# A change to a kernel

A Trainium2 kernel in raw Bass. Each change is traced through the code before it is run; then its result is given, and at the end why.

## The inputs

From the reference program:

~~~python
kernel_name = 'mk_vit_tower_cls_d1_tok_img512_r4_086c2f'
~~~

The reference program's inputs, by name, type and shape:

~~~text
x: float32 [64, 2, 104, 104]
cls_tok: float32 [1, 1, 128]
L0_tok_gamma: float32 [10, 104, 104]
L0_tok_beta: float32 [10, 104, 104]
L0_tok_W: float32 [128, 10, 8, 8]
L0_tok_b: float32 [128]
L0_attn_Wq: float32 [128, 128]
L0_attn_Wk: float32 [128, 128]
L0_attn_Wv: float32 [128, 128]
L0_attn_memory0: float32 [128, 128]
L0_ffn_W: float32 [7, 160, 160]
L0_ffn_b: float32 [7, 160]
~~~

## The kernel

This version passes the check below. Parts that the changes do not touch are left out, as marked.

~~~python
from contextlib import ExitStack
import concourse.bass as bass
from concourse import mybir
F32 = mybir.dt.float32
F32R = mybir.dt.float32r
ALU = mybir.AluOpType
ACT = mybir.ActivationFunctionType
AX = mybir.AxisListType
P = 128
B = 64
E = 128
S = 104
HALF = 4
N = S // (2 * HALF)
PATCHES = N * N
SHIFTS = 5
LR = 0.01
LN_EPS = 1e-5
TOK_EPS = 1e-7
PIXELS = 2 * SHIFTS * S * S
TILES = (PATCHES + 1) // 2
PER_GROUP = 4
GROUPS = (TILES + PER_GROUP - 1) // PER_GROUP
TOKENS = 2 * PER_GROUP
COLS = TOKENS * B
EARLY = 5
LEAD = 2
START = -LEAD * PER_GROUP
CONV_END = 71
ROW_SLOTS = 4
ROW = (N + N + 1) * B
RING = 2 * N
G_SLOTS = 10
VALUE_SLOTS = 8
STATE_SLOTS = 8
H_SLOTS = 5
H2_SLOTS = 6
OUT_SLOTS = 6
PRODUCTS = 3
TERM_ROWS = PRODUCTS * TOKENS * 2
STAT_CHUNKS = [(0, 16), (16, 16), (32, 20), (52, 16), (68, 16), (84, 12), (96, 8)]
STATS = [(0, 4, "mid", 3), (100, 4, "mid", 3), (0, 4, "edge", 2), (100, 4, "edge", 2),
         (4, 48, "edge", 3), (52, 44, "edge", 3), (96, 4, "edge", 3)] + [(4 * q, 4, "mid", 5) for q in range(1, 25)]
WQ, WK, WV, MEM, IDENT, SAME = range(6)
def tokens_of(g):
    return range(TOKENS * g, min(TOKENS * g + TOKENS, PATCHES))
def tiles_of(g):
    return range(PER_GROUP * g, min(PER_GROUP * g + PER_GROUP, TILES))
TOP, BOTTOM = 3, 1
LAST_ROW = N * (N - 1)
# ... lines 51 to 64 left out
def conv_items(g):
    return [(g, s, a, n) for s in range(SHIFTS) for a, n in pieces(g, s)]
LATE_ITEMS = [item for g in range(EARLY, GROUPS) for item in conv_items(g)]
LATE_COST = [n for _, _, _, n in LATE_ITEMS]
FIRST = (2, 2, 1, 1, 1, 1, 1, 1)
def late_item_step(i):
    if i < sum(FIRST):
        return START + next(k for k in range(len(FIRST)) if i < sum(FIRST[:k + 1]))
    return int(sum(LATE_COST[sum(FIRST):i]) / sum(LATE_COST[sum(FIRST):]) * CONV_END)
ITEM_STEPS = [late_item_step(i) for i in range(len(LATE_ITEMS))]
GROUP_STEP = {g: max(st for (gi, _, _, _), st in zip(LATE_ITEMS, ITEM_STEPS) if gi == g) for g in range(EARLY, GROUPS)}
def last_group_of_row(r):
    return (N * r + N - 1) // TOKENS
TAIL = PER_GROUP * (GROUPS - 4)
BACK = 4
def sum_step(t):
    return t - t % PER_GROUP + 1 + t % PER_GROUP // 2
def add_step(g):
    return PER_GROUP * g + 2 * PER_GROUP - 1
def affine_step(g):
    return add_step(g) + 1 + PER_GROUP
def finish_step(t):
    return affine_step(t // PER_GROUP) + 1 + t % PER_GROUP
LAST = GROUPS - 2
LAST_TILES = range(PER_GROUP * LAST, TILES)
EARLY_ROWS = 4
BY_SCALAR = ((2, 4), (3, 4), (4, 3), (4, 4))
ROW_4_TOKENS = {-7: (3, 0, 5), -6: (3, 5, 4), -4: (3, 9, 4), -3: (4, 0, 4), -2: (4, 4, 4), -1: (4, 8, 5)}
EARLY_TOKENS = TOKENS * EARLY
CORNER = 3 * N
def pool_scales(r, s):
    return SHIFTS * (r - 1) + s + 1 - len([at for at in BY_SCALAR if at <= (r, s)])
FIRST_SCALES = (-7, -5, -4, -3, -2)
def scale_step(r, s):
    if r == EARLY_ROWS:
        return FIRST_SCALES[s]
    g = last_group_of_row(r - 2)
    steps = [st for (gi, si, _, _), st in zip(LATE_ITEMS, ITEM_STEPS) if gi == g and si == s]
    return 1 + max(steps)
LATE_SCALES = [(r, s, scale_step(r, s)) for r in range(EARLY_ROWS, N) for s in range(SHIFTS)
               if (r, s) not in BY_SCALAR + ((N - 1, BOTTOM + 1),)]
def tower(nc, x_rows, x_windows, first_offsets, first_gamma, gamma, beta, weight, top_weight, last_row, smalls, bias, owners, cls_tok,
          out, parked):
    with ExitStack() as ctx:
        def sb(name, shape, dtype=F32):
            return ctx.enter_context(nc.sbuf_tensor(name, shape, dtype))
        def pb(name):
            return ctx.enter_context(nc.psum_tensor(name, [P, 512], F32))
        def sem(name):
            return ctx.enter_context(nc.semaphore(name))
# ... lines 115 to 164 left out
        last_var = sb("last_var", [P, PER_GROUP + 1])
# ... lines 166 to 175 left out
        conv_ps = [pb("conv0"), pb("conv1")]
        turn_ps = pb("turn")
        vr_ps = pb("vr_ps")
        first_ps = pb("first_ps")
        out_ps = pb("outs")
        dve_ps = pb("dve")
        second_ps = pb("second_ps")
# ... lines 183 to 241 left out
        g_ready = sem("g_ready")
# ... lines 243 to 253 left out
        vr_ready = sem("vr_ready")
        cls_state_done = sem("cls_state_done")
        first_done = sem("first_done")
        second_done = sem("second_done")
        state_ready = sem("state_ready")
        out_done = sem("out_done")
        h2_ready = sem("h2_ready")
        ln2_stats_ready = sem("ln2_stats_ready")
        ln2_mv_ready = sem("ln2_mv_ready")
# ... lines 263 to 266 left out
        last_three_ready = sem("last_three_ready")
        out_scaled = sem("out_scaled")
        pool_h2_ready = sem("pool_h2_ready")
        last_stored = sem("last_stored")
        def tile_no(t):
            return t + 2
        def states_to(t):
            return 1 + 2 * (t + 1)
        def gain_of(t):
            return ln2_gain[:, ln2_col(t):ln2_col(t) + 1]
        def shift_of(t):
            return ln2_shift[:, ln2_col(t):ln2_col(t) + 1]
        def out_bank(g):
            return {LAST - 1: turn_ps, LAST: conv_ps[0], LAST + 1: vr_ps}.get(g, out_ps)
        def turn_bank(g):
            return turn_ps if g <= LAST else conv_ps[0]
        def vr_bank(t):
            if t in (1, 3):
                return second_ps
            return conv_ps[1] if t >= TAIL + PER_GROUP and t % 2 == 0 else vr_ps
        def rho_of(t):
            return last_rstd[:, t - LAST_TILES[0]:t - LAST_TILES[0] + 1] if t in LAST_TILES else rstd[
                :, t // PER_GROUP, t % PER_GROUP:t % PER_GROUP + 1]
        def high_of(g):
            return last_high[:] if g > LAST else g_high[:, g % 2, 0:len(tiles_of(g)) * E]
        def low_of(g):
            return last_low[:] if g > LAST else g_low[:, g % 2, 0:len(tiles_of(g)) * E]
        def ln2_tiles(g):
            return LAST_TILES if g == LAST else tiles_of(g)
        def ln2_part(buf, g):
            return buf[:, g + BACK, PER_GROUP:PER_GROUP + len(ln2_tiles(g)) + (g == 0)]
        def banks_of(t):
            g = t // PER_GROUP
            if g == LAST - 1:
                return turn_ps, conv_ps[0]
            return (conv_ps[1], None) if g > LAST else (first_ps, second_ps)
        def ln2_col(t):
            return t if t < PER_GROUP else t + 1
        def ln2_cols(g):
            return ln2_col(ln2_tiles(g)[0]), ln2_col(ln2_tiles(g)[-1]) + (2 if g == 0 else 1)
        def last_cols(part):
            return (ln2_col(LAST_TILES[0]), ln2_col(LAST_TILES[3])) if part == 0 else (ln2_col(LAST_TILES[3]), ln2_col(TILES - 1) + 1)
        def last_part(buf, part):
            at = PER_GROUP + 3 * part
            return buf[:, LAST + BACK, at:at + 3 - part]
        def wait_scaled(eng, s, a, n):
            last = (a + n - 1) // N
            if a // N == 0:
                eng.wait_ge(scaled_first, s + 1)
            if a + n - 1 == CORNER:
                eng.wait_ge(corner_scaled, s + 1)
                last -= 1
            if (last, s) in BY_SCALAR:
                eng.wait_ge(scaled_by_scalar, BY_SCALAR.index((last, s)) + 1)
            elif last > 0:
                eng.wait_ge(scaled_rows, pool_scales(last, s))
        def wait_group(eng, g):
            if g < EARLY:
                eng.wait_ge(g_whole, g + 1)
            else:
                eng.wait_ge(g_ready, g + 1)
        def tile_of(buf, slots, t):
            at = (t % PER_GROUP) * E
            return buf[t // PER_GROUP % slots][:, at:at + E]
        def scale_shift(eng, r, s):
            offsets = (r if s < 3 else r - 1) % ROW_SLOTS
            right = N + (s - 1) % 2
            window = rows[:, r % ROW_SLOTS, 0:N] if s == 0 else rows[:, offsets, right:right + N]
            skip = 1 if r * N == CORNER else 0
            gains = gam_first[:, s] if r == 0 else gam[:, s, r * N + skip:r * N + N]
            if (r, s) == (N - 1, BOTTOM):
                gains = bottom[:, E:E + N]
            at = r % 2 * N
            return eng.tensor_tensor(scaled[:, s, at + skip:at + N], window[:, skip:N],
                                     gains.unsqueeze(2).to_broadcast([P, N - skip, B]), ALU.mult)
# ... lines 342 to 344 left out
            def load_row(r):
                if r >= ROW_SLOTS:
                    sp.wait_ge(scaled_rows, pool_scales(r - 3, SHIFTS - 1))
                    sp.wait_ge(scaled_by_scalar, len([at for at in BY_SCALAR if at[0] <= r - 3]))
                    if r - 3 >= CORNER // N:
                        sp.wait_ge(corner_scaled, SHIFTS)
                sp.dma_start(rows[:, r % ROW_SLOTS], x_windows[:, r]).then_inc(row_in[r % ROW_SLOTS], 16)
            def load_images(i):
                row, count = STAT_CHUNKS[i]
                sp.dma_start(images[:, row:row + count], x_rows[:, row:row + count]).then_inc(images_in[i], 16)
            def store(g):
                sp.wait_ge(result_ready, g + 1)
                count = len(tiles_of(g))
                block_of = result[g % OUT_SLOTS].rearrange("p (k e) -> p k e", e=E)
                for half in range(2):
                    sp.dma_start(out[:, bass.ds(1 + TOKENS * g + half, count, 2)],
                                 block_of[half * B:half * B + B, 0:count]).then_inc(stored[g % OUT_SLOTS], 16)
# ... lines 362 to 415 left out
        def _(pe):
            def conv(item):
                g, s, a, n = item
                if s == 0 and a == tokens_of(g)[0] and g >= 2:
                    pe.wait_ge(g_ready, g - 1)
                wait_scaled(pe, s, a, n)
                at, first = (a - tokens_of(g)[0]) * B, s == 0 and a == tokens_of(g)[0]
# ... lines 423 to 438 left out
            def conv_shifts(g, a, z):
                for item in conv_items(g):
                    if a <= item[1] < z:
                        conv(item)
            def late_conv(t, half):
                share = [i for i, st in enumerate(ITEM_STEPS) if st == t]
                mid = (len(share) + 1) // 2
                for i in share[:mid] if half == 0 else share[mid:]:
                    conv(LATE_ITEMS[i])
            def early(g):
                if g > 0:
                    pe.wait_ge(g_whole, g)
                    pe.wait_ge(h_ready, g)
                pe.matmul(turn_ps[:, 0:COLS], terms[:, g], own_scales[:], start=True, stop=True).then_inc(early_terms, 1)
            def turn(g):
                wait_group(pe, g)
                if 0 < g <= LAST:
                    pe.wait_ge(h_ready, g)
                for i in range(len(tiles_of(g))):
                    last = pe.transpose(turn_bank(g)[:, i * E:i * E + E], g_t[:, g % G_SLOTS, i * E:i * E + E],
                                        small[:, IDENT])
                last.then_inc(turned, 1)
            def vr(t):
                g, at = t // PER_GROUP, (t % PER_GROUP) * E
                pe.wait_ge(low_ready, g + 1)
                pe.wait_ge(vr_ready, tile_no(t) - (2 if t >= TAIL + PER_GROUP or 0 < t < PER_GROUP else 1))
                for i, (x, w) in enumerate(((low_of(g), w_high), (high_of(g), w_low), (high_of(g), w_high))):
                    last = pe.matmul(vr_bank(t)[:, 0:2 * E], x[:, at:at + E], w[:], start=(i == 0), stop=(i == 2))
                last.then_inc(vr_done, 1)
            def products(g):
                tiles = tiles_of(g)
                pe.wait_ge(vr_ready, tile_no(tiles[-1]))
                for t in tiles:
                    at, slot = (t % PER_GROUP) * E, t % VALUE_SLOTS
                    first_bank, second_bank = banks_of(t)
                    first = pe.matmul(first_bank[:, at:at + E], values[0:B, slot, 0], values[0:B, slot, 1], start=True,
                                      stop=True, skip_group_check=True)
                    if t < TILES - 1:
                        second = pe.matmul(second_bank[:, at:at + E], values[B:P, slot, 0], values[B:P, slot, 1], start=True,
                                           stop=True, skip_group_check=True)
                first.then_inc(first_done, len(tiles))
                if tiles[-1] < TILES - 1:
                    second.then_inc(second_done, len(tiles))
            def reads(g):
                tiles = tiles_of(g)
                for t in tiles:
                    at = (t % PER_GROUP) * E
                    pe.wait_ge(state_ready, min(states_to(t), states_to(TILES - 1) - 1))
                    for half in range(2 if t < TILES - 1 else 1):
                        a = half * B
                        last = pe.matmul(out_bank(g)[a:a + B, at:at + E], g_t[:, g % G_SLOTS, at + a:at + a + B],
                                         state[:, t % STATE_SLOTS, half], start=True, stop=True, skip_group_check=True)
                last.then_inc(out_done, len(tiles))
            def step(t):
                g, i = t // PER_GROUP, t % PER_GROUP
                if t == START:
                    late_conv(t, 0)
                if i == 0 and g + LEAD < GROUPS:
                    turn(g + LEAD)
                if t > START:
                    late_conv(t, 0)
                if t + PER_GROUP >= 0:
                    vr(t + PER_GROUP)
                if t == TAIL - 1:
                    turn(LAST)
                if i == 1 and g + LEAD + 1 < EARLY:
                    early(g + LEAD + 1)
                late_conv(t, 1)
                if i == 0 and g >= 0:
                    if g > 0:
                        pe.wait_ge(state_ready, states_to(t - 1))
                    products(g)
                    if g > 0:
                        pe.wait_ge(h2_ready, tile_no(t - PER_GROUP - 1))
                        reads(g - 1)
            def tail():
                g = TAIL // PER_GROUP
                pe.wait_ge(state_ready, states_to(TAIL - 1))
                products(g)
                turn(LAST + 1)
                vr(TAIL + 4)
                vr(TAIL + 5)
                pe.wait_ge(h2_ready, tile_no(TAIL - PER_GROUP - 1))
                reads(g - 1)
                vr(TAIL + 6)
                vr(TAIL + 7)
                pe.wait_ge(h_ready, GROUPS)
                products(g + 1)
                vr(TAIL + 8)
                vr(TAIL + 9)
                pe.wait_ge(out_scaled, PER_GROUP)
                reads(g)
                vr(TAIL + 10)
                vr(TAIL + 11)
                pe.wait_ge(state_ready, states_to(TAIL + 3))
                products(LAST)
                vr(TAIL + 12)
                products(LAST + 1)
                pe.wait_ge(state_ready, states_to(TAIL + 7))
                reads(g + 1)
                reads(LAST)
                reads(LAST + 1)
            pe.wait_ge(weight_in, 16)
            conv_shifts(0, 0, SHIFTS)
            pe.wait_ge(small_in, 16)
            pe.wait_ge(gamma_in, 16)
            pe.wait_ge(beta_in, 16)
            pe.wait_ge(ones_ready, 1)
            pe.wait_ge(owners_in, 32)
            for blk, ps in enumerate((turn_ps, second_ps)):
                count = P if blk == 0 else PATCHES - P
                for kind, table in enumerate((bet, gam)):
# ... lines 551 to 558 left out
            pe.wait_ge(centered, 3)
            pe.matmul(out_ps[:, 0:E], wk_c[:], wq_c[:], start=True, stop=True, skip_group_check=True)
            pe.matmul(out_ps[:, E:2 * E], center[:], small[:, WV], start=True, stop=True,
                      skip_group_check=True).then_inc(products_done, 1)
            pe.matmul(first_ps[:, 0:E], wq_c[:], small[:, MEM], start=True, stop=False, skip_group_check=True)
            conv_shifts(1, 0, SHIFTS)
            pe.wait_ge(cls_t_ready, 1)
            pe.wait_ge(w_vr_ready, 2)
            pe.matmul(vr_ps[:, 0:2 * E], cls_t[:], w_vr[:], start=True, stop=True).then_inc(vr_done, 1)
            pe.wait_ge(table_low_ready, 2)
            pe.wait_ge(picks_ready, 2)
# ... lines 570 to 595 left out
            conv_shifts(EARLY - 1, 4, SHIFTS)
            pe.wait_ge(state_ready, 1)
            pe.matmul(out_ps[:, 0:E], cls_t[:], state[:, STATE_SLOTS - 1, 1], start=True,
                      stop=True).then_inc(out_done, 1)
# ... lines 600 to 603 left out
        def _(act):
            def group_out(g):
                cols = len(tokens_of(g)) * B
                if g < EARLY:
                    act.wait_ge(conv_step, SHIFTS * (g + 1))
                else:
                    act.wait_ge(group_done, g - EARLY + 1)
                if g >= G_SLOTS:
                    act.wait_ge(out_done, tile_no(tiles_of(g - G_SLOTS)[-1]))
                act.copy(g_t[:, g % G_SLOTS, 0:cols], conv_ps[g % 2][:, 0:cols]).then_inc(g_ready, 1)
            def scale_token(t, s):
                r, j = t // N, t % N
                window = rows[:, r % ROW_SLOTS, j] if s == 0 else rows[
                    :, (r if s < 3 else r - 1) % ROW_SLOTS, N + (s - 1) % 2 + j]
                return act.activation(scaled[:, s, t % RING], window, ACT.Identity, scale=gam[:, s, t:t + 1])
            def scale_here(r, s):
                for j in range(1 if r * N == CORNER else 0, N):
                    last = scale_part(r, s, j)
                last.then_inc(scaled_by_scalar, 1)
            def scale_part(r, s, j):
                act.wait_ge(row_in[r % ROW_SLOTS], 16 * (r // ROW_SLOTS + 1))
                act.wait_ge(gamma_in, 16)
                act.wait_ge(conv_step, SHIFTS * last_group_of_row(r - 2) + s + 1)
                return scale_token(r * N + j, s)
            def high(g):
                wait_group(act, g)
                if 2 <= g <= LAST:
                    act.wait_ge(vr_done, tile_no(tiles_of(g - 2)[-1]))
                act.copy(high_of(g), g_t[:, g % G_SLOTS, 0:len(tiles_of(g)) * E]).then_inc(high_ready, 1)
            def rows_out(g):
                act.wait_ge(turned, g + 1)
                if g >= H_SLOTS:
                    act.wait_ge(h2_ready, tile_no(tiles_of(g - H_SLOTS)[-1]))
                cols = len(tiles_of(g)) * E
                act.activation(h[g % H_SLOTS][:, 0:cols], turn_bank(g)[:, 0:cols], ACT.Identity,
                               scale=moments[:, 4:5]).then_inc(h_ready, 1)
            def values_out(t):
                act.wait_ge(vr_done, tile_no(t))
                act.wait_ge(rho_ready, min(t // PER_GROUP, LAST) + 2)
                act.activation(values[:, t % VALUE_SLOTS].rearrange("p a e -> p (a e)"), vr_bank(t)[:, 0:2 * E], ACT.Identity,
                               scale=rho_of(t)).then_inc(vr_ready, 1)
            def finish(t):
                g = t // PER_GROUP
                act.wait_ge(ln2_affine_ready, LAST + 2 if t in LAST_TILES[3:] else min(g, LAST) + 1)
                if t == tiles_of(g)[0] and g >= OUT_SLOTS:
                    act.wait_ge(stored[g % OUT_SLOTS], 32 * (g // OUT_SLOTS))
                return act.activation(tile_of(result, OUT_SLOTS, t), tile_of(h2, H2_SLOTS, t), ACT.Identity,
                                      scale=gain_of(t), bias=shift_of(t))
            def finish_next(t):
                last = finish(t)
                if t % PER_GROUP == PER_GROUP - 1:
                    last.then_inc(result_ready, 1)
            def out_copy(t):
                g, at = t // PER_GROUP, (t % PER_GROUP) * E
                act.wait_ge(out_done, tile_no(tiles_of(g)[-1]))
                act.activation(tile_of(h2, H2_SLOTS, t), out_bank(g)[:, at:at + E], ACT.Identity,
                               scale=rho_of(t)).then_inc(out_scaled, 1)
            def finish_cls():
                act.wait_ge(ln2_affine_ready, 1)
                act.activation(cls_result[:], cls_h2[:], ACT.Identity, scale=ln2_gain[:, PER_GROUP:PER_GROUP + 1],
                               bias=ln2_shift[:, PER_GROUP:PER_GROUP + 1])
            def step(t):
                g, i = t // PER_GROUP, t % PER_GROUP
                if i == 0 and g + LEAD < GROUPS:
                    high(g + LEAD)
                if t < 0 and i == 0:
                    rows_out(g + LEAD)
                if t + PER_GROUP >= 0:
                    values_out(t + PER_GROUP)
                if t >= 0 and i == 0 and g + LEAD < GROUPS:
                    rows_out(g + LEAD)
                if t in ROW_4_TOKENS:
                    s, first, count = ROW_4_TOKENS[t]
# ... lines 677 to 680 left out
                if t == finish_step(0):
                    finish_cls()
                for k in range(TILES):
                    if finish_step(k) == t < TAIL - 2:
                        finish_next(k)
                for done, st in GROUP_STEP.items():
                    if st == t:
                        group_out(done)
            def tail():
                rows_out(LAST)
                values_out(TAIL + 4)
                high(LAST)
                values_out(TAIL + 5)
                rows_out(LAST + 1)
                values_out(TAIL + 6)
                values_out(TAIL + 7)
                for t in range(TAIL - PER_GROUP, TAIL):
                    out_copy(t)
                high(LAST + 1)
                for t in range(TAIL - 15, TAIL - 12):
                    finish_next(t)
                for t in LAST_TILES[0:4]:
                    values_out(t)
                for t in range(TAIL, TAIL + 4):
                    out_copy(t)
                values_out(LAST_TILES[4])
                for t in range(TAIL - 12, TAIL - 8):
                    finish_next(t)
                for t in range(TAIL - 8, TAIL - 6):
                    finish_next(t)
                for t in range(TAIL + 4, TAIL + 8):
                    out_copy(t)
                for t in range(TAIL - 6, LAST_TILES[0]):
                    finish_next(t)
                act.wait_ge(stored[LAST % OUT_SLOTS], 32 * (LAST // OUT_SLOTS))
                finish(LAST_TILES[0])
                finish(LAST_TILES[1])
                finish(LAST_TILES[4]).then_inc(result_ready, 2)
                act.wait_ge(result_ready, LAST + 2)
                act.wait_ge(last_three_ready, 1)
                act.dma_start(out[:, bass.ds(2 + TOKENS * LAST, PER_GROUP, 2)],
                              result[LAST % OUT_SLOTS].rearrange("p (k e) -> p k e", e=E)[B:P]).then_inc(last_stored, 16)
            act.dma_start(cls_col[:], cls_tok.rearrange("(e o) -> e o", o=1)).then_inc(cls_in, 16)
            act.dma_start(cls_h[B:P], cls_tok.partition_broadcast(B)).then_inc(cls_in, 16)
            act.wait_ge(owners_zero, 1)
            act.dma_start(own[0:TERM_ROWS], owners).then_inc(owners_in, 16)
            act.dma_start(bias_row[0:1], bias.unsqueeze(0)).then_inc(owners_in, 16)
            act.wait_ge(zeros_ready, 1)
            act.copy(terms[:], zeros[:].unsqueeze(1).to_broadcast([P, GROUPS, E])).then_inc(terms_zero, 1)
            act.wait_ge(cls_in, 32)
            act.wait_ge(cls_padded, 1)
# ... lines 732 to 739 left out
            group_out(0)
            for blk, ps in enumerate((turn_ps, second_ps)):
                count = P if blk == 0 else PATCHES - P
                act.wait_ge(tables_done, blk + 1)
                act.copy(term_parts[0:count, blk, :, 0],
                         ps[0:count, 0:2 * E].rearrange("p (k e) -> p k e", e=E)).then_inc(table_high_ready, 1)
            act.wait_ge(products_done, 1)
            act.copy(w_vr[:, 0:E], out_ps[:, 0:E]).then_inc(w_vr_ready, 1)
            act.mul(w_vr[:, E:2 * E], out_ps[:, E:2 * E], LR).then_inc(w_vr_ready, 1)
            act.wait_ge(w_vr_ready, 2)
            act.copy(w_high[:], w_vr[:]).then_inc(w_high_ready, 1)
# ... lines 751 to 760 left out
            act.copy(terms[0:TERM_ROWS, 0:PER_GROUP], turn_ps[0:TERM_ROWS].rearrange("p (g e) -> p g e", e=E))
            act.copy(terms[0:TERM_ROWS, PER_GROUP], second_ps[0:TERM_ROWS, 0:E]).then_inc(early_rows_ready, 1)
            scale_here(2, 4)
            group_out(2)
            act.wait_ge(cls_state_done, 1)
            act.copy(state[:, STATE_SLOTS - 1, 1], first_ps[:, 0:E]).then_inc(state_ready, 1)
            act.wait_ge(row_in[CORNER // N], 16)
            for s in range(SHIFTS):
# ... lines 769 to 780 left out
        def _(dve):
            def whole(g):
                dve.wait_ge(early_terms, g + 1)
                dve.wait_ge(g_ready, g + 1)
                dve.tensor_tensor(g_t[:, g % G_SLOTS], turn_ps[:, 0:COLS], g_t[:, g % G_SLOTS],
                                  ALU.add).then_inc(g_whole, 1)
            def ln1_stats_of(t):
                g = t // PER_GROUP
                dve.wait_ge(h_ready, g + 1)
                op = dve.bn_stats(ln1_stats[:, t + 1], tile_of(h, H_SLOTS, t))
                if t == tiles_of(g)[-1]:
                    op.then_inc(ln1_stats_ready, 1)
            def first_state(t):
                dve.wait_ge(first_done, t + 1)
                if t >= STATE_SLOTS:
                    dve.wait_ge(out_done, tile_no(t - STATE_SLOTS))
                dve.wait_ge(state_ready, states_to(t - 1))
                at = (t % PER_GROUP) * E
                dve.tensor_tensor(state[:, t % STATE_SLOTS, 0], banks_of(t)[0][:, at:at + E], state[:, (t - 1) % STATE_SLOTS, 1],
                                  ALU.add).then_inc(state_ready, 1)
            def second_state(t):
                dve.wait_ge(second_done, t + 1)
                dve.wait_ge(state_ready, states_to(t) - 1)
                at = (t % PER_GROUP) * E
                dve.tensor_tensor(state[:, t % STATE_SLOTS, 1], banks_of(t)[1][:, at:at + E], state[:, t % STATE_SLOTS, 0],
                                  ALU.add).then_inc(state_ready, 1)
            def ln1_moments(tiles):
                dve.wait_ge(ln1_stats_ready, tiles[-1] // PER_GROUP + 2)
                for t in tiles:
                    last = dve.bn_aggr(ln1_mv[:, t + 1], ln1_stats[:, t + 1])
                last.then_inc(ln1_mv_ready, 1)
            def ln1_variance(tiles, to):
                a, z = tiles[0] + 1, tiles[-1] + 2
                dve.wait_ge(ln1_mv_ready, min(tiles[0] // PER_GROUP, LAST) + 2)
                dve.tensor_scalar(to, ln1_mv[:, a:z, 1], powers[:, 10:11], moments[:, 3:4], ALU.add,
                                  ALU.mult).then_inc(ln1_var_ready, 1)
            def add_out(t):
                g, at, a = t // PER_GROUP, (t % PER_GROUP) * E, P if t < TILES - 1 else B
                bank = out_bank(g)
                dve.wait_ge(out_done, tile_no(tiles_of(g)[-1]))
                if t % PER_GROUP == 0 and g >= H2_SLOTS:
                    dve.wait_ge(result_ready, g - H2_SLOTS + 1)
                dve.scalar_tensor_tensor(tile_of(h2, H2_SLOTS, t)[0:a], bank[0:a, at:at + E], rho_of(t)[0:a],
                                         tile_of(h, H_SLOTS, t)[0:a], ALU.mult, ALU.add).then_inc(h2_ready, 1)
            def ln2_stats_of(t):
                if TAIL - PER_GROUP <= t < LAST_TILES[0]:
                    dve.wait_ge(pool_h2_ready, t // PER_GROUP - TAIL // PER_GROUP + 2)
                else:
                    dve.wait_ge(h2_ready, tile_no(t if t < TAIL else t - 3 * PER_GROUP))
                dve.bn_stats(ln2_stats[:, ln2_col(t)], tile_of(h2, H2_SLOTS, t)).then_inc(ln2_stats_ready, 1)
            def finish_here(t):
                return dve.tensor_scalar(tile_of(result, OUT_SLOTS, t), tile_of(h2, H2_SLOTS, t), gain_of(t), shift_of(t),
                                         ALU.mult, ALU.add)
            def add_cls():
                dve.wait_ge(out_done, 1)
                dve.scalar_tensor_tensor(cls_h2[B:P], out_ps[B:P, 0:E], cls_rho[B:P], cls_h[B:P], ALU.mult,
                                         ALU.add).then_inc(h2_ready, 1)
            def cls_stats():
                dve.wait_ge(h2_ready, 1)
                dve.bn_stats(ln2_stats[:, PER_GROUP], cls_h2[:]).then_inc(ln2_stats_ready, 1)
            def group_stats(g):
                for t in tiles_of(g):
                    ln2_stats_of(t)
            def ln2_moments(g, part=0):
                a, z = ln2_cols(g) if g < LAST else last_cols(part)
                dve.wait_ge(ln2_stats_ready, z)
                for c in range(a, z):
                    last = dve.bn_aggr(ln2_mv[:, c], ln2_stats[:, c])
                last.then_inc(ln2_mv_ready, 1)
            def ln2_variance(g, part=0):
                a, z = ln2_cols(g) if g < LAST else last_cols(part)
                dve.wait_ge(ln2_mv_ready, g + 1 + part)
                to = ln2_part(var, g) if g < LAST else last_part(var, part)
                dve.tensor_scalar(to, ln2_mv[:, a:z, 1], LN_EPS, None, ALU.add).then_inc(ln2_var_ready, 1)
            def ln2_affine(g, part=0):
                a, z = ln2_cols(g) if g < LAST else last_cols(part)
                roots = ln2_part(rstd, g) if g < LAST else last_part(rstd, part)
                if g < LAST - BACK:
                    dve.wait_ge(rho_ready, g + BACK + 2)
                else:
                    dve.wait_ge(ln2_rstd_ready, g - (LAST - BACK) + 1 + part)
                dve.scalar_tensor_tensor(ln2_gain[:, a:z], unit[:, 0:z - a], 1.0, roots, ALU.mult, ALU.add)
                dve.scalar_tensor_tensor(ln2_shift[:, a:z], ln2_mv[:, a:z, 0], -1.0, roots, ALU.mult,
                                         ALU.mult).then_inc(ln2_affine_ready, 1)
            def step(t):
# ... lines 866 to 877 left out
                for k in fresh:
                    ln1_stats_of(k)
                if t == -3:
                    add_cls()
                if t == -2:
                    cls_stats()
                for k in range(GROUPS):
                    if add_step(k) == t - 1:
                        group_stats(k)
                for k in range(GROUPS):
                    if add_step(k) == t:
                        for m in tiles_of(k):
                            add_out(m)
                for k in range(GROUPS):
                    if add_step(k) == t - 1:
                        ln2_moments(k)
                        ln2_variance(k)
                if i == 2 and ahead < GROUPS:
                    ln1_moments(tiles_of(ahead))
                    ln1_variance(tiles_of(ahead), var[:, ahead, 0:PER_GROUP])
                if i == 2 and ahead + 1 < EARLY:
                    whole(ahead + 1)
                for k in range(GROUPS):
                    if affine_step(k) == t:
                        ln2_affine(k)
            def tail():
                g = TAIL // PER_GROUP
                group_stats(g - 2)
                ln2_moments(g - 2)
                ln2_variance(g - 2)
                ln2_affine(g - 3)
                first_state(TAIL)
                ln1_stats_of(LAST_TILES[0])
                second_state(TAIL)
                ln1_stats_of(LAST_TILES[1])
                first_state(TAIL + 1)
                ln1_stats_of(LAST_TILES[2])
                second_state(TAIL + 1)
                ln1_stats_of(LAST_TILES[3])
                first_state(TAIL + 2)
                ln1_stats_of(LAST_TILES[4])
                second_state(TAIL + 2)
                ln1_moments(LAST_TILES)
                first_state(TAIL + 3)
                ln1_variance(LAST_TILES, last_var[:])
                second_state(TAIL + 3)
                ln2_affine(g - 2)
                first_state(TAIL + 4)
                second_state(TAIL + 4)
                first_state(TAIL + 5)
                second_state(TAIL + 5)
                ln2_stats_of(TAIL - 4)
                first_state(TAIL + 6)
                ln2_stats_of(TAIL - 3)
                second_state(TAIL + 6)
                ln2_stats_of(TAIL - 2)
                first_state(TAIL + 7)
                ln2_stats_of(TAIL - 1)
                second_state(TAIL + 7)
                ln2_moments(g - 1)
                ln2_variance(g - 1)
                first_state(LAST_TILES[0])
                second_state(LAST_TILES[0])
                ln2_stats_of(TAIL)
                first_state(LAST_TILES[1])
                ln2_stats_of(TAIL + 1)
                second_state(LAST_TILES[1])
                ln2_stats_of(TAIL + 2)
                first_state(LAST_TILES[2])
                ln2_stats_of(TAIL + 3)
                second_state(LAST_TILES[2])
                ln2_affine(g - 1)
                first_state(LAST_TILES[3])
                ln2_moments(g)
                second_state(LAST_TILES[3])
                ln2_variance(g)
                first_state(LAST_TILES[4])
                group_stats(g + 1)
                ln2_moments(g + 1)
                ln2_variance(g + 1)
                for t in LAST_TILES[0:3]:
                    add_out(t)
                for t in LAST_TILES[0:3]:
                    ln2_stats_of(t)
                ln2_moments(LAST, 0)
                ln2_variance(LAST, 0)
                for t in LAST_TILES[3:]:
                    add_out(t)
                for t in LAST_TILES[3:]:
                    ln2_stats_of(t)
                ln2_moments(LAST, 1)
                ln2_variance(LAST, 1)
                ln2_affine(g)
                ln2_affine(g + 1)
                ln2_affine(LAST, 0)
                dve.wait_ge(ln2_affine_ready, LAST + 1)
                dve.wait_ge(stored[LAST % OUT_SLOTS], 32 * (LAST // OUT_SLOTS))
                finish_here(LAST_TILES[2])
                ln2_affine(LAST, 1)
                dve.wait_ge(ln2_affine_ready, LAST + 2)
                finish_here(LAST_TILES[3]).then_inc(last_three_ready, 1)
            dve.memset(zeros[:], 0.0).then_inc(zeros_ready, 1)
            dve.memset(cls_t[:], 0.0).then_inc(cls_padded, 1)
            dve.memset(cls_h[0:B], 0.0)
            dve.memset(cls_h2[0:B], 0.0)
            dve.memset(scale_cols[:], 0.0).then_inc(scale_cols_zero, 1)
# ... lines 984 to 1007 left out
            dve.wait_ge(weight_means_ready, 2)
            dve.tensor_scalar(w_minus[:], w_mv[:, :, 0], -1.0, None, ALU.mult).then_inc(weight_means_ready, 1)
            dve.wait_ge(cls_in, 32)
            dve.bn_stats(ln1_stats[:, 0], cls_h[:]).then_inc(ln1_stats_ready, 1)
            dve.wait_ge(ln1_stats_ready, 1)
            dve.bn_aggr(ln1_mv[:, 0], ln1_stats[:, 0]).then_inc(ln1_mv_ready, 1)
            dve.wait_ge(ln1_mv_ready, 1)
            dve.tensor_scalar(cls_var[:], ln1_mv[:, 0, 1:2], LN_EPS, None, ALU.add).then_inc(ln1_var_ready, 1)
            dve.wait_ge(picks_ready, 1)
            for kind in range(2):
# ... lines 1018 to 1055 left out
            dve.wait_ge(image_sums_done, 1)
            dve.tensor_scalar(moments[:, 0:1], both[:, 0:1], 1.0 / PIXELS ** 2, None, ALU.mult).then_inc(stats_step, 1)
            dve.tensor_scalar(moments[:, 6:7], both[:, 0:1], -1.0 / PIXELS, None, ALU.mult).then_inc(stats_step, 1)
            dve.wait_ge(stats_step, 5)
            dve.tensor_scalar(moments[:, 2:3], both[:, 0:1], moments[:, 0:1], TOK_EPS, ALU.mult,
# ... lines 1061 to 1080 left out
        def _(pool):
            def scale(r, s):
                if s == 0:
                    pool.wait_ge(row_in[r % ROW_SLOTS], 16 * (r // ROW_SLOTS + 1))
                if r >= 2:
                    pool.wait_ge(conv_step, SHIFTS * last_group_of_row(r - 2) + s + 1)
                if (r, s) == (N - 1, BOTTOM):
                    pool.wait_ge(bottom_in, 16)
                scale_shift(pool, r, s).then_inc(scaled_rows, 2 if (r, s) == (N - 1, BOTTOM) else 1)
            def low(g):
                pool.wait_ge(high_ready, g + 1)
                pool.tensor_tensor(low_of(g), g_t[:, g % G_SLOTS, 0:len(tiles_of(g)) * E], high_of(g),
                                   ALU.subtract).then_inc(low_ready, 1)
            def power(g):
                back, cols = g - BACK, PER_GROUP
                pool.wait_ge(ln1_var_ready, g + 2)
                if back >= 0:
                    pool.wait_ge(ln2_var_ready, back + 1)
                    cols = 2 * PER_GROUP + (back == 0)
                pool.tensor_tensor(rstd[:, g, 0:cols], var[:, g, 0:cols], powers[:, 0:cols], ALU.pow).then_inc(rho_ready, 1)
            def add_outs(g):
                pool.wait_ge(out_scaled, tiles_of(g)[-1] - TAIL + PER_GROUP + 1)
                pool.tensor_tensor(h2[g % H2_SLOTS], h2[g % H2_SLOTS], h[g % H_SLOTS], ALU.add).then_inc(pool_h2_ready, 1)
            def ln2_power(g):
                pool.wait_ge(ln2_var_ready, g + 1)
                pool.tensor_tensor(ln2_part(rstd, g), ln2_part(var, g), powers[:, 0:PER_GROUP],
                                   ALU.pow).then_inc(ln2_rstd_ready, 1)
            def last_power(part):
                pool.wait_ge(ln2_var_ready, LAST + 1 + part)
                pool.tensor_tensor(last_part(rstd, part), last_part(var, part), powers[:, 0:3 - part],
                                   ALU.pow).then_inc(ln2_rstd_ready, 1)
            def step(t):
                g, i = t // PER_GROUP, t % PER_GROUP
                if i == 0 and g + LEAD < GROUPS:
                    low(g + LEAD)
                if i == 3 and g + LEAD < GROUPS:
                    power(g + LEAD)
                for r, s, st in LATE_SCALES:
                    if st == t:
                        scale(r, s)
            def tail():
                ln2_power(LAST - 4)
                low(LAST)
                pool.wait_ge(ln1_var_ready, LAST + 2)
                pool.tensor_tensor(last_rstd[:], last_var[:], powers[:, 0:PER_GROUP + 1], ALU.pow).then_inc(rho_ready, 1)
                low(LAST + 1)
                add_outs(TAIL // PER_GROUP - 1)
                ln2_power(LAST - 3)
                add_outs(TAIL // PER_GROUP)
                ln2_power(LAST - 2)
                add_outs(TAIL // PER_GROUP + 1)
                ln2_power(LAST - 1)
                last_power(0)
                last_power(1)
            pool.memset(powers[:, 0:9], -0.5)
            pool.memset(powers[:, 9:10], 0.5).then_inc(consts_ready, 1)
            for a, z in ((0, 2), (2, 4), (4, 5), (5, 6), (6, 7), (7, len(STATS))):
                _, n_rows, cols, w = STATS[a]
                count = n_rows * (S - 2 * HALF if cols == "mid" else 2 * HALF)
                pool.memset(stat_w[:, 0, 2 * a:2 * z], float(w * count // 2))
                last = pool.memset(stat_w[:, 1, 2 * a:2 * z], float(w))
            last.then_inc(consts_ready, 1)
            pool.wait_ge(gamma_in, 16)
            for r in range(1, EARLY_ROWS):
                for s in range(SHIFTS):
                    if r == 2 and s == 0:
                        pool.wait_ge(consts_ready, 2)
                        pool.wait_ge(ln1_var_ready, 1)
                        pool.tensor_tensor(cls_rho[:], cls_var[:], powers[:, 0:1], ALU.pow).then_inc(rho_ready, 1)
                    if r == EARLY_ROWS - 1 and s == 1:
                        pool.wait_ge(image_var_ready, 1)
                        pool.tensor_tensor(moments[:, 4:6], moments[:, 3:4].to_broadcast([P, 2]), powers[:, 8:10],
                                           ALU.pow).then_inc(image_power_ready, 1)
                    if (r, s) not in BY_SCALAR:
# ... lines 1155 to 1158 left out
def kernel(x, cls_tok, L0_tok_gamma, L0_tok_beta, L0_tok_W, L0_tok_b, L0_attn_Wq, L0_attn_Wk, L0_attn_Wv,
# ... lines 1160 to 1163 left out
    def windows(a):
        m = a.shape[0]
        a = a.reshape(m, 2, N, 2, HALF, N, 2, HALF)
        return a.transpose(3, 6, 1, 4, 7, 0, 2, 5).reshape(P, m, N, N)
# ... lines 1168 to 1189 left out
    arrays = {
# ... lines 1191 to 1201 left out
        "owners": np.tile(np.repeat(np.eye(TOKENS, dtype=np.float32), 2, axis=0), (PRODUCTS, 1)),
# ... lines 1203 to 1206 left out
    for name, a in arrays.items():
        in_map[name] = np.ascontiguousarray(a)
        args.append(nc.dram_tensor(name, in_map[name].shape, F32, kind="ExternalInput").ap())
    args.append(nc.dram_tensor("out", (B, PATCHES + 1, E), F32, kind="ExternalOutput").ap())
    args.append(nc.dram_tensor("parked", (PATCHES, 2, 2, E), F32, kind="Internal").ap())
# ... lines 1212 to 1214 left out
~~~

## The check

Each version is built for the chip and then run in the instruction-level simulator with its race detector on. The run must end, and the outputs must be finite and agree with the reference within bounds. A version can fail by a data race, a semaphore race, a deadlock, NaN or inf, wrong values, a read of memory that it has not written, or a refusal by the build. The simulator fills memory that was never written with NaN and refuses most reads of bytes that still belong to an earlier tile.

## Change 1, to the kernel above

~~~diff
--- before.py
+++ after.py
@@ -277,12 +277,14 @@
         def shift_of(t):
             return ln2_shift[:, ln2_col(t):ln2_col(t) + 1]
         def out_bank(g):
-            return {LAST - 1: turn_ps, LAST: conv_ps[0], LAST + 1: vr_ps}.get(g, out_ps)
+            return {LAST - 1: turn_ps, LAST: conv_ps[0], LAST + 1: first_ps}.get(g, out_ps)
         def turn_bank(g):
             return turn_ps if g <= LAST else conv_ps[0]
         def vr_bank(t):
             if t in (1, 3):
                 return second_ps
+            if t in LAST_TILES[2:]:
+                return second_ps if t % 2 else first_ps
             return conv_ps[1] if t >= TAIL + PER_GROUP and t % 2 == 0 else vr_ps
         def rho_of(t):
             return last_rstd[:, t - LAST_TILES[0]:t - LAST_TILES[0] + 1] if t in LAST_TILES else rstd[
@@ -299,7 +301,9 @@
             g = t // PER_GROUP
             if g == LAST - 1:
                 return turn_ps, conv_ps[0]
-            return (conv_ps[1], None) if g > LAST else (first_ps, second_ps)
+            if g == LAST:
+                return conv_ps[1], vr_ps
+            return (second_ps, None) if g > LAST else (first_ps, second_ps)
         def ln2_col(t):
             return t if t < PER_GROUP else t + 1
         def ln2_cols(g):
@@ -513,24 +517,24 @@
                         reads(g - 1)
             def tail():
                 g = TAIL // PER_GROUP
+                vr(TAIL + 4)
                 pe.wait_ge(state_ready, states_to(TAIL - 1))
                 products(g)
                 turn(LAST + 1)
-                vr(TAIL + 4)
                 vr(TAIL + 5)
+                vr(TAIL + 6)
                 pe.wait_ge(h2_ready, tile_no(TAIL - PER_GROUP - 1))
                 reads(g - 1)
-                vr(TAIL + 6)
                 vr(TAIL + 7)
                 pe.wait_ge(h_ready, GROUPS)
                 products(g + 1)
                 vr(TAIL + 8)
                 vr(TAIL + 9)
-                pe.wait_ge(out_scaled, PER_GROUP)
-                reads(g)
+                pe.wait_ge(state_ready, states_to(TAIL + 3))
                 vr(TAIL + 10)
                 vr(TAIL + 11)
-                pe.wait_ge(state_ready, states_to(TAIL + 3))
+                pe.wait_ge(h2_ready, tile_no(TAIL - 1))
+                reads(g)
                 products(LAST)
                 vr(TAIL + 12)
                 products(LAST + 1)
@@ -690,27 +694,24 @@
                 rows_out(LAST)
                 values_out(TAIL + 4)
                 high(LAST)
+                rows_out(LAST + 1)
                 values_out(TAIL + 5)
-                rows_out(LAST + 1)
                 values_out(TAIL + 6)
+                high(LAST + 1)
                 values_out(TAIL + 7)
-                for t in range(TAIL - PER_GROUP, TAIL):
-                    out_copy(t)
-                high(LAST + 1)
                 for t in range(TAIL - 15, TAIL - 12):
                     finish_next(t)
                 for t in LAST_TILES[0:4]:
                     values_out(t)
+                values_out(LAST_TILES[4])
                 for t in range(TAIL, TAIL + 4):
                     out_copy(t)
-                values_out(LAST_TILES[4])
-                for t in range(TAIL - 12, TAIL - 8):
-                    finish_next(t)
-                for t in range(TAIL - 8, TAIL - 6):
+                for t in range(TAIL - 12, TAIL - 9):
                     finish_next(t)
                 for t in range(TAIL + 4, TAIL + 8):
                     out_copy(t)
-                for t in range(TAIL - 6, LAST_TILES[0]):
+                finish_next(TAIL - 9)
+                for t in range(TAIL - 8, LAST_TILES[0]):
                     finish_next(t)
                 act.wait_ge(stored[LAST % OUT_SLOTS], 32 * (LAST // OUT_SLOTS))
                 finish(LAST_TILES[0])
@@ -823,10 +824,10 @@
                 dve.scalar_tensor_tensor(tile_of(h2, H2_SLOTS, t)[0:a], bank[0:a, at:at + E], rho_of(t)[0:a],
                                          tile_of(h, H_SLOTS, t)[0:a], ALU.mult, ALU.add).then_inc(h2_ready, 1)
             def ln2_stats_of(t):
-                if TAIL - PER_GROUP <= t < LAST_TILES[0]:
-                    dve.wait_ge(pool_h2_ready, t // PER_GROUP - TAIL // PER_GROUP + 2)
+                if TAIL <= t < LAST_TILES[0]:
+                    dve.wait_ge(pool_h2_ready, t // PER_GROUP - TAIL // PER_GROUP + 1)
                 else:
-                    dve.wait_ge(h2_ready, tile_no(t if t < TAIL else t - 3 * PER_GROUP))
+                    dve.wait_ge(h2_ready, tile_no(t if t < TAIL else t - 2 * PER_GROUP))
                 dve.bn_stats(ln2_stats[:, ln2_col(t)], tile_of(h2, H2_SLOTS, t)).then_inc(ln2_stats_ready, 1)
             def finish_here(t):
                 return dve.tensor_scalar(tile_of(result, OUT_SLOTS, t), tile_of(h2, H2_SLOTS, t), gain_of(t), shift_of(t),
@@ -922,31 +923,33 @@
                 ln1_variance(LAST_TILES, last_var[:])
                 second_state(TAIL + 3)
                 ln2_affine(g - 2)
+                for t in range(TAIL - 4, TAIL):
+                    add_out(t)
                 first_state(TAIL + 4)
+                ln2_stats_of(TAIL - 4)
                 second_state(TAIL + 4)
+                ln2_stats_of(TAIL - 3)
                 first_state(TAIL + 5)
+                ln2_stats_of(TAIL - 2)
                 second_state(TAIL + 5)
-                ln2_stats_of(TAIL - 4)
+                ln2_stats_of(TAIL - 1)
                 first_state(TAIL + 6)
-                ln2_stats_of(TAIL - 3)
+                ln2_moments(g - 1)
                 second_state(TAIL + 6)
-                ln2_stats_of(TAIL - 2)
+                ln2_variance(g - 1)
                 first_state(TAIL + 7)
-                ln2_stats_of(TAIL - 1)
                 second_state(TAIL + 7)
-                ln2_moments(g - 1)
-                ln2_variance(g - 1)
                 first_state(LAST_TILES[0])
                 second_state(LAST_TILES[0])
+                ln2_affine(g - 1)
+                first_state(LAST_TILES[1])
                 ln2_stats_of(TAIL)
-                first_state(LAST_TILES[1])
+                second_state(LAST_TILES[1])
                 ln2_stats_of(TAIL + 1)
-                second_state(LAST_TILES[1])
+                first_state(LAST_TILES[2])
                 ln2_stats_of(TAIL + 2)
-                first_state(LAST_TILES[2])
+                second_state(LAST_TILES[2])
                 ln2_stats_of(TAIL + 3)
-                second_state(LAST_TILES[2])
-                ln2_affine(g - 1)
                 first_state(LAST_TILES[3])
                 ln2_moments(g)
                 second_state(LAST_TILES[3])
@@ -957,18 +960,18 @@
                 ln2_variance(g + 1)
                 for t in LAST_TILES[0:3]:
                     add_out(t)
+                ln2_affine(g)
                 for t in LAST_TILES[0:3]:
                     ln2_stats_of(t)
                 ln2_moments(LAST, 0)
                 ln2_variance(LAST, 0)
                 for t in LAST_TILES[3:]:
                     add_out(t)
+                ln2_affine(g + 1)
                 for t in LAST_TILES[3:]:
                     ln2_stats_of(t)
                 ln2_moments(LAST, 1)
                 ln2_variance(LAST, 1)
-                ln2_affine(g)
-                ln2_affine(g + 1)
                 ln2_affine(LAST, 0)
                 dve.wait_ge(ln2_affine_ready, LAST + 1)
                 dve.wait_ge(stored[LAST % OUT_SLOTS], 32 * (LAST // OUT_SLOTS))
@@ -1099,7 +1102,7 @@
                     cols = 2 * PER_GROUP + (back == 0)
                 pool.tensor_tensor(rstd[:, g, 0:cols], var[:, g, 0:cols], powers[:, 0:cols], ALU.pow).then_inc(rho_ready, 1)
             def add_outs(g):
-                pool.wait_ge(out_scaled, tiles_of(g)[-1] - TAIL + PER_GROUP + 1)
+                pool.wait_ge(out_scaled, tiles_of(g)[-1] - TAIL + 1)
                 pool.tensor_tensor(h2[g % H2_SLOTS], h2[g % H2_SLOTS], h[g % H_SLOTS], ALU.add).then_inc(pool_h2_ready, 1)
             def ln2_power(g):
                 pool.wait_ge(ln2_var_ready, g + 1)
@@ -1124,11 +1127,10 @@
                 pool.wait_ge(ln1_var_ready, LAST + 2)
                 pool.tensor_tensor(last_rstd[:], last_var[:], powers[:, 0:PER_GROUP + 1], ALU.pow).then_inc(rho_ready, 1)
                 low(LAST + 1)
-                add_outs(TAIL // PER_GROUP - 1)
+                add_outs(TAIL // PER_GROUP)
                 ln2_power(LAST - 3)
-                add_outs(TAIL // PER_GROUP)
+                add_outs(TAIL // PER_GROUP + 1)
                 ln2_power(LAST - 2)
-                add_outs(TAIL // PER_GROUP + 1)
                 ln2_power(LAST - 1)
                 last_power(0)
                 last_power(1)
~~~

### Trace

1. The hunks in order.
- Bank maps: `out_bank(21)` goes from vr_ps to first_ps. `vr_bank` sends tiles 82 and 84 to first_ps and tile 83 to second_ps. `banks_of` gives group 20 conv_ps[1] and vr_ps, and group 21 second_ps.
- PE tail: `vr(TAIL + 4)` moves to the head, `vr(TAIL + 6)` ahead of reads(17), and reads(18) behind vr(83). The `out_scaled` wait becomes `h2_ready`, and the `state_ready` wait moves earlier.
- ACT tail: the out_copy calls for tiles 68..71 go. rows_out(21), high(21) and values_out(84) move up, and the finishes are reordered.
- DVE: `ln2_stats_of` thresholds change, add_out of 68..71 is added, and stats, moments and affine calls shift.
- Pool: add_outs(17) goes, and the `out_scaled` threshold drops by 4.

2. Constants: N=13, PATCHES=169, TILES=85, GROUPS=22, LAST=20, TAIL=72, LAST_TILES=80..84. Group 18 is tiles 72..75, 19 is 76..79, 20 is 80..83, and 21 is tile 84.

3. Counters. `vr_ready` is t+2 after values_out(t). `h2_ready` is 73 after add_out(71), because cls gives 1. add_out(80) then gives 74, and `tile_no(t - 2 * PER_GROUP)` at t=80 is 74; at t=84 it is 78. Pool's add_outs(18) waits 75-72+1=4 and add_outs(19) waits 8, while out_copy now increments 8 times. `pool_h2_ready` needs 1 for group 18 and 2 for group 19. The counts agree.

4. out_ps handover. Group 17 is now read by DVE, `dve.scalar_tensor_tensor(tile_of(h2, ...)`, which waits `out_done` >= 73. PE's `pe.wait_ge(h2_ready, tile_no(TAIL - 1))` is >= 73, so all four reads finish before reads(18) overwrites out_ps. For h2 slot 17%6=5, add_out(68) waits `result_ready` >= 12, which covers group 11. The removed ACT path left no reader of `out_scaled` at the old numbers.

5. first_ps and second_ps. products(18) fills both, and DVE empties them in states 72..75. vr(82) and vr(83) follow `state_ready` >= states_to(75)=153, the last of those increments. vr(84) on first_ps waits `vr_ready` >= 84, so values_out(82) is done. products(21) on second_ps waits >= 86, after values_out(83). reads(21) on first_ps follows the same wait in PE order, after values_out(84).

6. conv_ps[1] and vr_ps for group 20. products(20) waits `vr_ready` >= tile_no(83)=85, which covers values_out(80) from conv_ps[1] and values_out(81) from vr_ps. turn_ps and conv_ps[0] in products(19) stay behind `h_ready` >= 22. reads(19) and reads(20) stay behind `state_ready` >= 161.

7. The moved vr(76). Its bank is conv_ps[1], since 76 >= 76 and is even. Who used conv_ps[1] last? Group 21's convolution goes to `conv_ps[g % 2]` = conv_ps[1], and it is emptied by `act.copy(g_t[...], conv_ps[g % 2][:, 0:cols])` with cols=64. So vr(76), writing columns 0:256 of that bank, must come after group_out(21).

8. When does ACT issue group_out(21)? GROUP_STEP comes from `int(sum(...)/sum(...) * CONV_END)`. The body of `pieces` is left out, but group 21 holds only token 168, so its last item costs 1. The late total is at most 129*5=645 less ten early items, so the last step is int(71*(1 - 1/about 600)) = 70. In ACT's step(70), `values_out(t + PER_GROUP)` = values_out(74) comes first and the loop `group_out(done)` comes last. values_out(75) belongs to step 71.

9. What does PE wait for before vr(76)? Inside vr: `low_ready` >= 20, met by low(19), whose high(19) is issued in ACT's step 68; and `vr_ready` >= tile_no(76)-2 = 76, met by values_out(74). Both precede group_out(21) on ACT. Earlier on PE, vr(75) at step 71 also waits `vr_ready` >= 76. turn(20) waits `g_ready` >= 21, which is group_out(20), and `h_ready` >= 20, which is rows_out(19) at step 68. None reaches `g_ready` >= 22.

10. Can an indirect path order it? The old tail put two guards before vr(76): products(18) with `vr_ready` >= 77, meaning values_out(75), which follows group_out(21) on ACT; and turn(21), whose wait_group asks `g_ready` >= 22. The new tail places vr(76) ahead of both and ahead of `state_ready` >= 145. That state wait, had it come first, concerns tiles up to 71 only. PE's own program order places the group 21 convolution before vr(76), but says nothing of ACT's read. Some lines of `conv` are left out; convolution of group 21 cannot itself wait for the copy of its finished result.

11. Consequence. After turn(20), PE may start vr(76)'s `start=True` matmul into conv_ps[1] while ACT's copy of columns 0:64 has not run or is in progress. The Trainium skill states that a TensorE write and a ScalarE read on one bank and quadrant at once raise a collision, and that engines are ordered only by semaphores. The two accesses also share bytes. vr(75) and four transposes usually give ACT time, so values may well come out right; the ordering is nevertheless absent. The finding is a PSUM race.

12. Remaining order, for deadlock. ACT holds the out_copies until values_out(84). That needs vr(84), behind reads(18) and products(20), which need add_out(68..71) and values 80..83; neither needs an out_copy. DVE's ln2_affine(17) needs Pool's ln2_power(17), behind add_outs(18) and out_copy(72..75), and those need nothing later on DVE. ln2_affine(18) needs add_outs(19), from reads(19), which wait for states of 79, earlier on DVE. add_out(84) wants `result_ready` >= 16, which finish_next(63) provides after out_copy(79). No cycle appears.

13. values slots and h slots: values_out(80) reuses slot 0 of tile 72, and vr(80) follows products(18) on PE. rows_out(21) waits `h2_ready` >= 69, and slot 1's group 16 is added by then. high(21) writes last_high, which no other group uses. These close.

14. Weighing. The one fault found is vr(76) against group_out(21) on conv_ps[1], with a missing order on every schedule although a clash only on some. The bank swaps and counters otherwise hold. The forecast is a data race reported by the detector; what remains uncertain is whether it reports an unordered pair whose timing happens to be safe.

Verdict before the run: it fails with a data race (chance of passing: 24 in 100).

### Result

The version failed with a data race.

~~~text
PsumBankConflict: PSUM bank conflict (core 0): PE WRITE(conv1) and the earlier Activation READ(conv1) both use PSUM bank 1, partitions 0-31, and nothing orders them: the earlier instruction is Activation instruction #272 and engine PE is only synchronized with Activation instructions through #271.
Prior Instruction I-2601 : ACT TensorCopy wait:S[out_done]>=49 out=[dt.float32@g_t_set+512:[[5120, 128], [1, 64]]] in=[dt.float32@conv1_set:[[512, 128], [1, 64]]]  update:S[g_ready]++1
Current Instruction I-1696 :  PE Matmult wait:S[vr_ready]>=76 out=[dt.float32@conv1_set:[[512, 128], [1, 256]]] in=[dt.float32r@w_high_set:[[256, 128], [1, 256]], dt.float32r@g_low_set+512:[[1024, 128], [1, 128]]] start_tensor_calc=True stop_tensor_calc=False tile_size=(128, 128) tile_position=(0, 0) 
~~~

## Trying a fix

Steps 7 to 11 found this: the PE write to conv1, `vr_ready` >= 76, is vr(76), and Activation #272, `out_done` >= 49, is group_out(21), while PE knows Activation only through #271. A repair needs `g_ready` >= 22 before vr(76); `wait_group` supplies it without moving a call.

~~~diff
--- before.py
+++ after.py
@@ -518,4 +518,5 @@
             def tail():
                 g = TAIL // PER_GROUP
+                wait_group(pe, LAST + 1)
                 vr(TAIL + 4)
                 pe.wait_ge(state_ready, states_to(TAIL - 1))
~~~

`g_ready` reaches 22 only when group_out(21) has completed, so its read of conv1 precedes the write. ACT issues that copy before values_out(75), and it needs only the group 21 convolution and old reads, all earlier on PE, so no cycle arises. The later swaps of first_ps, second_ps and vr_ps each have a `vr_ready` or `state_ready` wait. The remaining risk is a second race or semaphore fault hidden behind the first, perhaps in left-out lines. Chance of passing: 88 in 100.

The patched version passed the check.

The run confirms that the added `wait_group(pe, LAST + 1)` cures the fault: with it the check reports no race and no deadlock. The patched version was not run on a chip. The order it adds is the one that was missing. It gives up any start of vr(76) before group_out(21) ends, while vr(76) stays ahead of products(18). That the copy comes before values_out(75), and what it waits for, rests partly on left-out lines. The try says that a repair needs `g_ready` >= 22, which is too strict: by step 10, a wait for `vr_ready` >= 77 before vr(76) would order the pair too, since values_out(75) follows group_out(21) on ACT. That repair was not run.

## Why change 1 failed

The Trainium skill gives the deciding rule. Its Architecture page says that engines are ordered only by semaphores, and its PSUM page says that PE and ACT on one bank and quadrant at the same time collide. Before the change, `products(g)` and `turn(LAST + 1)` both stood ahead of `vr(TAIL + 4)` on PE, and their waits ordered it. A chip could be harmed where the two overlap, by a collision error and wrong data; not run.

The trace in hindsight. Steps 7 to 11 decided it and hold. Step 8 relied on the left-out `pieces` to put the copy in step 70, and step 10 on left-out lines of `conv`; the message agrees with the missing order that both led to. Step 11's remark that earlier PE work "usually give ACT time" is a guess that no run shows. The doubt in step 14, whether the detector reports an unordered pair with safe timing, is narrowed: this pair was reported for its missing order, whatever its timing. No second fault showed, and the patched version passed, which agrees with the bank swaps, the counters and the absence of a cycle in steps 3 to 6, 12 and 13.

To carry over. When a matmul is moved ahead of other calls on its queue, list the waits inside the calls it now precedes, and check that what remains still covers the last read or write of its PSUM bank by another engine.
